# Two mixture-of-experts layers with multi-head attention between them

A Trainium2 kernel in Tile, and a series of changes to it. Each change is traced through the code, then its result is given.

Layer 0 normalizes, routes and scatters the tokens to 32 experts, and its results reach `ys` in DRAM, where row `K` of each token holds the residual plus the shared expert. Projections then build `kT` and `v`, and attention walks 8 blocks of 512 queries, 4 head groups and 32 key tiles, 1024 steps in all. Layer 1's routing of each finished block but the last, with the shared expert for blocks 0 to 2, is a generator, `both`, which `front` advances one piece at a time at chosen steps of the next block. Block inputs rotate through two slots of tag `x`. `tc.manual_schedule(engines=ORDERED)` keeps PE, Activation, DVE and SP in code order, while Tile adds the waits for data and for slots.

## The inputs

The reference program's inputs, by name, type and shape:

~~~text
L0_attn_x: float32 [1, 4096, 256]
L0_attn_qkv_w: float32 [768, 256]
L0_attn_qkv_b: float32 [768]
L0_attn_proj_w: float32 [256, 256]
L0_attn_proj_b: float32 [256]
L0_ffn_Wg: float32 [256, 32]
L0_ffn_W1: float32 [32, 256, 128]
L0_ffn_W2: float32 [32, 128, 256]
L0_ffn_W3: float32 [32, 256, 128]
L0_ffn_Ws1: float32 [256, 256]
L0_ffn_Ws2: float32 [256, 256]
L0_ffn_Ws3: float32 [256, 256]
~~~

## The kernel

This version passes the check below. Parts that the changes do not touch are left out, as marked.

~~~python
from contextlib import ExitStack
import concourse.bass as bass
import concourse.tile as tile
from concourse import mybir
from concourse._compat import with_exitstack
from concourse.bass_isa import ReduceOp
from concourse.masks import make_identity, make_upper_triangular
F32 = mybir.dt.float32
I32 = mybir.dt.int32
U32 = mybir.dt.uint32
AF = mybir.ActivationFunctionType
ALU = mybir.AluOpType
AX = mybir.AxisListType
PSUM = bass.MemoryType.PSUM
DRAM = bass.MemoryType.DRAM
P = 128
T = 4096
D = 256
NT = T // P
NC = D // P
EPS = 1e-5
NH = 16
HD = 16
HP = 32
NG = NH * HP // P
HG = NH // NG
HV = HD + 1
QB = 512
QT = QB // P
NQB = T // QB
SCALE = 0.25
SAFE = 60.0
E = 32
K = 4
H = 128
HS = 256
CAP = 4 * T * K // E
S0 = 512
LOW = 256
BO = 128
NOV = 24
NOVMAX = 112
NSLOT = E * S0 + NOVMAX * BO
CLEARED = E * S0 + NOV * BO
LATER = (3, 4, 5, 6)
PIECES = 24
RW = D + 2 * K
KR = K + 1
BIG = float(1 << 20)
ORDERED = {getattr(mybir.EngineType, n) for n in ("PE", "Activation", "DVE", "SP")}
@with_exitstack
def kernel_body(
    ctx: ExitStack,
    tc: tile.TileContext,
    x: bass.AP,
    wqkv: bass.AP,
    bqk: bass.AP,
    bv: bass.AP,
    wproj: bass.AP,
    bproj: bass.AP,
    wg: bass.AP,
    wexp: bass.AP,
    ws13: bass.AP,
    ws2: bass.AP,
    out: bass.AP,
):
    nc = tc.nc
    const = ctx.enter_context(tc.tile_pool(name="const", bufs=1))
    dram = ctx.enter_context(tc.tile_pool(name="dram", bufs=1, space=DRAM))
    x_in = x.rearrange("b (t p) d -> p (b t) d", p=P)
    x_out = out.rearrange("b (t p) d -> p (b t) d", p=P)
    xgs = [dram.tile([NSLOT + P, RW], F32, name=f"xg{i}") for i in range(2)]
    ys = dram.tile([NSLOT + T * KR, D], F32, name="ys")
    by_token = ys[NSLOT:, :].rearrange("(t p k) d -> p t k d", p=P, k=KR)
    x1 = dram.tile([T, D], F32, name="x1")
    x1_at = x1[:].rearrange("(t p) d -> p t d", p=P)
    xTd = dram.tile([len(LATER), P, NC * QB], F32, name="xTd")
    qd = dram.tile([NQB, NG // 2, 2 * HG, HV, QB], F32, name="qd")
    ident = const.tile([P, P], F32, name="ident")
    make_identity(nc, ident[:])
    before = const.tile([P, P], F32, name="before")
    make_upper_triangular(nc, before[:], val=1.0, diag=False)
    ones = const.tile([P, P], F32, name="ones")
    nc.gpsimd.memset(ones[:], 1.0)
    def iota(name, shape, pattern, base, step):
        t = const.tile(shape, F32, name=name)
        nc.gpsimd.iota(
            t[:], pattern, base=base, channel_multiplier=step, allow_small_or_imprecise_dtypes=True
        )
        return t
# ... lines 91 to 95 left out
    first = const.tile([P, E], F32, name="first")
    nc.vector.tensor_scalar(first[:], iota_e[:], float(S0), None, ALU.mult)
    zeros = const.tile([P, RW], F32, name="zeros")
    nc.vector.memset(zeros[:], 0.0)
    wg_sb = const.tile([P, NC, E], F32, name="wg_sb")
    nc.scalar.dma_start(wg_sb[:], wg.rearrange("(c p) e -> p c e", p=P))
    ws13_sb = const.tile([P, NC, 2 * HS], F32, name="ws13_sb")
    nc.scalar.dma_start(ws13_sb[:], ws13.rearrange("(c p) h -> p c h", p=P))
    ws2_sb = const.tile([P, HS // P, D], F32, name="ws2_sb")
    nc.scalar.dma_start(ws2_sb[:], ws2.rearrange("(c p) d -> p c d", p=P))
    wproj_sb = const.tile([P, NG // 2, D], F32, name="wproj_sb")
# ... lines 107 to 113 left out
    bqk_sb = const.tile([P, 2 * NG], F32, name="bqk_sb")
    nc.scalar.dma_start(bqk_sb[:], bqk)
    def normalize(pool, xt, xn, n, on_act=False):
        mv = pool.tile([P, n, 2], F32, tag="mv", name="mv")
        for i in range(n):
            st = pool.tile([P, 6], F32, tag="st", name="st")
            nc.vector.bn_stats(st[:], xt[:, i, :])
            nc.vector.bn_aggr(mv[:, i, :], st[:])
        ve = pool.tile([P, n], F32, tag="ve", name="ve")
        nc.vector.tensor_scalar(ve[:], mv[:, :, 1], EPS, None, ALU.add)
        r = pool.tile([P, n], F32, tag="r", name="r")
        r2 = pool.tile([P, n], F32, tag="r2", name="r2")
        nc.vector.tensor_scalar(
            r2[:].bitcast(I32), ve[:].bitcast(I32), 1, None, ALU.arith_shift_right
        )
        nc.vector.tensor_scalar(
            r[:].bitcast(I32), r2[:].bitcast(I32), -1.0, float(0x5F3759DF), ALU.mult, ALU.add
        )
        for _ in range(3):
            nc.vector.scalar_tensor_tensor(r2[:], r[:], -0.5, r[:], ALU.mult, ALU.mult)
            nc.vector.tensor_mul(r2[:], r2[:], ve[:])
            nc.vector.scalar_tensor_tensor(r[:], r2[:], 1.5, r[:], ALU.add, ALU.mult)
        yield
        if on_act:
            nc.vector.scalar_tensor_tensor(r2[:], mv[:, :, 0], -1.0, r[:], ALU.mult, ALU.mult)
        for i in range(n):
            if on_act:
                nc.scalar.activation(
                    xn[i], xt[:, i, :], AF.Identity, bias=r2[:, i : i + 1], scale=r[:, i : i + 1]
                )
            else:
                nc.vector.tensor_scalar(
                    xn[i], xt[:, i, :], mv[:, i, 0:1], r[:, i : i + 1], ALU.subtract, ALU.mult
                )
    def turned(pm, xn, n, xT, copy):
        for c in range(NC):
            for i0 in range(0, n, QT):
                tp = pm.tile([P, QB], F32, tag="m", name="tp")
                for i in range(QT):
                    nc.tensor.transpose(
                        tp[:, i * P : (i + 1) * P], xn[i0 + i][:, c * P : (c + 1) * P], ident[:]
                    )
                copy(xT[:, c, i0 * P : (i0 + QT) * P], tp[:])
                yield
    class Layer:
        def __init__(self, index, keep, n, copy):
            self.index, self.n, self.copy = index, n, copy
            self.xg = xgs[index]
            self.nch = NT // n
            self.wk = keep.tile([P, NT, K], F32, name=f"wk{index}")
            self.sidx = keep.tile([P, NT, K], I32, name=f"sidx{index}")
            for name, m in (("count", E), ("held", E), ("total", 1), ("shift", E)):
                t = keep.tile([P, m], F32, name=f"{name}{index}")
                nc.vector.memset(t[:], 0.0)
                setattr(self, name, t)
            self.given = keep.tile([P, 3, self.nch, E], F32, name=f"given{index}")
        def route(self, ch, xt, pool, pm):
            n, t0 = self.n, ch * self.n
            count, held, total, shift = self.count, self.held, self.total, self.shift
            chunk = slice(t0, t0 + n)
            shape = [P, n, E]
            def tile(shape, name, dtype=F32, bufs=1):
                return pool.tile(shape, dtype, tag=name, name=name, bufs=bufs)
            def over_e(a):
                return a.unsqueeze(2).to_broadcast(shape)
            def over_t(a):
                return a.unsqueeze(1).to_broadcast(shape)
            xr = tile([P, n, RW], "xr", bufs=3 if self.index == 0 else 2)
            xT = tile([P, NC, n * P], "xT", bufs=self.nch if self.index == 0 else 1)
            self.xT = xT
            rows = [xr[:, i, 0:D] for i in range(n)]
            yield from normalize(pool, xt, rows, n, on_act=self.index == 0)
            yield
            yield from turned(pm, rows, n, xT, self.copy)
            lg = pm.tile([P, n, E], F32, tag="m", name="lg")
            for t in range(n):
# ... lines 190 to 201 left out
            nc.scalar.activation(sc[:], sc[:], AF.Exp)
            yield
            den = tile([P, n], "den_e")
            nc.vector.tensor_reduce(den[:], sc[:], AX.X, ALU.add)
            nc.vector.reciprocal(den[:], den[:])
            nc.vector.tensor_tensor(sc[:], sc[:], over_e(den[:]), ALU.mult)
            top = tile([P, n, 8], "top")
            idx = tile([P, n, 8], "idx", U32)
            for t in range(n):
                nc.vector.max(top[:, t, :], sc[:, t, :])
                nc.vector.max_index(idx[:, t, :], top[:, t, :], sc[:, t, :])
            nc.vector.tensor_scalar(
                xr[:, :, D + K :], iota_y[:, :n, :], float(t0 * P * KR), None, ALU.add
            )
            idxf = xr[:, :, D : D + K]
            nc.vector.tensor_copy(idxf, idx[:, :, 0:K])
            yield
            hot = [tile(shape, f"hot{k}") for k in range(K)]
            mask = tile(shape, "mask")
# ... lines 221 to 226 left out
            nc.vector.tensor_add(mask[:], mask[:], hot[3][:])
            yield
            pos_ps = pm.tile([P, 2, n, E], F32, tag="m", name="pos_ps")
            for i, lhs in ((0, ones), (1, before)):
# ... lines 231 to 243 left out
            nc.vector.tensor_add(pos[:], cum[:, 0:n, :], pos_ps[:, 1])
            yield
            need = tile([P, E], "need")
            nc.vector.tensor_scalar(need[:], count[:], float(BO - 1 - S0), 0.0, ALU.add, ALU.max)
            needi = tile([P, E], "needi", I32)
            nc.vector.tensor_copy(needi[:], need[:])
            nc.vector.tensor_scalar(
# ... lines 251 to 270 left out
            over = tile(shape, "over")
            nc.vector.tensor_scalar(over[:], pos[:], float(CAP), BIG, ALU.is_ge, ALU.mult)
            nc.vector.tensor_tensor(over[:], over[:], over_t(first[:]), ALU.add)
            step = tile(shape, "step")
# ... lines 275 to 285 left out
            nc.vector.tensor_copy(held[:], need[:])
            yield
            slot = tile([P, n, K], "slot")
            for k in range(K):
                nc.vector.tensor_mul(hot[k][:], hot[k][:], pos[:])
                nc.vector.tensor_reduce(slot[:, :, k], hot[k][:], AX.X, ALU.add)
            beyond = tile([P, n, K], "beyond")
            nc.vector.tensor_scalar(beyond[:], slot[:], BIG, -BIG, ALU.is_ge, ALU.mult)
            nc.vector.tensor_add(self.sidx[:, chunk, :], slot[:], beyond[:])
            nc.vector.tensor_scalar(beyond[:], slot[:], BIG, 0.5, ALU.is_lt, ALU.mult)
            nc.vector.tensor_mul(self.wk[:, chunk, :], top[:, :, 0:K], beyond[:])
            group = f"scatter{self.index}"
            for t in range(n):
                for k in range(K):
                    ins = nc.gpsimd.indirect_dma_start(
                        out=self.xg[:],
                        out_offset=bass.IndirectOffsetOnAxis(
                            ap=self.sidx[:, t0 + t, k : k + 1], axis=0
                        ),
# ... lines 305 to 309 left out
            yield
        def shared(self, ch, xt, xT, pool, pm):
            nh = HS // P
            for i0 in range(0, self.n, QT):
                hT = pool.tile([P, nh, QB], F32, tag="shT", name="shT")
                for hc in range(nh):
                    u = pool.tile([P, QB], F32, tag="u", name="u")
                    for j in range(2):
                        ps = pm.tile([P, QB], F32, tag="m", name="sh_ps")
                        h0 = j * HS + hc * P
                        for c in range(NC):
                            nc.tensor.matmul(
                                ps[:],
                                ws13_sb[:, c, h0 : h0 + P],
                                xT[:, c, i0 * P : (i0 + QT) * P],
                                start=(c == 0),
                                stop=(c == NC - 1),
                            )
                        if j == 0:
                            th = pool.tile([P, QB], F32, tag="th", name="th")
                            nc.scalar.activation(th[:], ps[:], AF.Tanh, scale=0.5)
                            nc.vector.scalar_tensor_tensor(
                                u[:], th[:], 1.0, ps[:], ALU.add, ALU.mult
                            )
                        else:
                            nc.vector.tensor_mul(hT[:, hc, :], u[:], ps[:])
                        yield
                for i in range(0, QT, 2):
                    o = pm.tile([P, 2, D], F32, tag="m", name="so")
                    for j in range(2):
                        for hc in range(nh):
                            nc.tensor.matmul(
                                o[:, j, :],
                                hT[:, hc, (i + j) * P : (i + j + 1) * P],
                                ws2_sb[:, hc, :],
                                start=(hc == 0),
                                stop=(hc == nh - 1),
                            )
                    t = i0 + i
                    nc.vector.scalar_tensor_tensor(
                        xt[:, t : t + 2, :], o[:], 0.25, xt[:, t : t + 2, :], ALU.mult, ALU.add
                    )
                    yield
            t0 = ch * self.n
            nc.sync.dma_start(by_token[:, t0 : t0 + self.n, K, :], xt[:])
        def shared_half(self, xt, xT, t0, pool, pm, bufs=3):
            nh = HS // P
            made = []
            for hc in range(nh):
                pair = []
                for j in range(2):
                    ps = pm.tile([P, QB], F32, tag="m", name="sh_ps")
# ... lines 362 to 371 left out
                th = pool.tile([P, QB], F32, tag="th", name="th", bufs=2 * bufs - 2)
                nc.scalar.activation(th[:], pair[0][:], AF.Tanh, scale=0.5)
                made.append((th, *pair))
            yield
            hT = pool.tile([P, nh, QB], F32, tag="shT", name="shT", bufs=bufs)
            for hc, (th, h1, h3) in enumerate(made):
                u = pool.tile([P, QB], F32, tag="u", name="u")
                nc.vector.scalar_tensor_tensor(u[:], th[:], 1.0, h1[:], ALU.add, ALU.mult)
                nc.vector.tensor_mul(hT[:, hc, :], u[:], h3[:])
            yield
            for i in range(0, QT, 2):
                o = pm.tile([P, 2, D], F32, tag="m", name="so")
# ... lines 384 to 393 left out
                nc.vector.scalar_tensor_tensor(part, o[:], 0.25, part, ALU.mult, ALU.add)
            nc.sync.dma_start(by_token[:, t0 : t0 + QT, K, :], xt)
            yield
        def low(self, pool):
            least = pool.tile([P, 1], F32, name="least", bufs=1)
            nc.vector.tensor_reduce(least[:], self.count[:], AX.X, ALU.min)
            flag = pool.tile([P, 1], I32, name="low", bufs=1)
            nc.vector.tensor_scalar(flag[:], least[:], float(LOW), None, ALU.is_lt)
            return flag
        def clear_low(self, pool):
            n = LOW // P
            shape = [P, E, n]
            at = pool.tile(shape, F32, name="at", bufs=1)
            nc.gpsimd.iota(
                at[:],
                [[0, E], [P, n]],
                base=0,
# ... lines 411 to 413 left out
            row = pool.tile(shape, F32, name="low_row", bufs=1)
# ... lines 415 to 421 left out
            count = self.count[:].unsqueeze(2).to_broadcast(shape)
            nc.vector.tensor_tensor(at[:], at[:], count, ALU.is_lt)
            nc.vector.tensor_scalar(at[:], at[:], float(NSLOT), None, ALU.mult)
            nc.vector.tensor_add(row[:], row[:], at[:])
            away = pool.tile([P, 1], F32, name="low_away", bufs=1)
            nc.vector.tensor_scalar(away[:], iota_p[:], float(NSLOT), None, ALU.add)
            rowi = pool.tile([P, E * n], I32, name="low_rowi", bufs=1)
# ... lines 429 to 431 left out
            for i in range(E * n):
                nc.gpsimd.indirect_dma_start(
                    out=self.xg[:],
                    out_offset=bass.IndirectOffsetOnAxis(ap=rowi[:, i : i + 1], axis=0),
                    in_=zeros[:],
                    in_offset=None,
                )
        def experts(self, low=None):
            if low is not None:
                few = nc.values_load(low[0:1, 0:1], min_val=0, max_val=1)
                with tc.If(few > 0), tc.tile_pool(name="low", bufs=1) as pool:
                    self.clear_low(pool)
            with (
                tc.tile_pool(name=f"expert{self.index}", bufs=3, reuse_waits="tile") as pool,
                tc.tile_pool(name=f"ps_t{self.index}", bufs=2, space=PSUM) as ps_t,
                tc.tile_pool(name=f"ps_h{self.index}", bufs=4, space=PSUM) as ps_h,
                tc.tile_pool(name=f"ps_o{self.index}", bufs=2, space=PSUM) as ps_o,
# ... lines 449 to 462 left out
        def share_out(self, pool, pm, scratch):
            def tile(n, name, dtype=F32, pool=pool):
                name = f"{name}_{self.index}"
                return pool.tile([P, n], dtype, tag=name, name=name, bufs=1)
            self.wrow = tile(NOVMAX, "wrow", I32)
            self.eb = tile(NOVMAX, "eb")
            self.more = tile(1, "more", I32)
            nc.vector.tensor_scalar(self.more[:], self.total[:], float(NOV), None, ALU.is_gt)
            whole = tile(1, "whole", I32, scratch)
            nc.vector.tensor_copy(whole[:], iota_p[:])
            nc.vector.tensor_scalar(
# ... lines 474 to 482 left out
            for h in range(self.nch // nch):
                columns = tile(3, f"columns{h}")
                for i in range(3):
                    tp = pm.tile([P, P], F32, tag="m", name="given_ps")
# ... lines 487 to 493 left out
                nc.vector.tensor_scalar(member[:], iota_b[:], columns[:, 0:1], None, ALU.is_ge)
                nc.vector.tensor_scalar(inside[:], iota_b[:], end[:], None, ALU.is_lt)
                nc.vector.tensor_mul(member[:], member[:], inside[:])
                halves.append((member, columns))
            ps = pm.tile([P, NOVMAX], F32, tag="m", name="eb_ps")
# ... lines 499 to 511 left out
        def clear_rest(self, pool, ps_t, halves):
            nch = P // E
            taken = pool.tile([P, nch, E], F32, tag="taken", name="taken", bufs=1)
# ... lines 515 to 521 left out
            tp = ps_t.tile([P, P], F32, tag="tp", name="taken_ps")
            nc.tensor.transpose(tp[:], taken[:].rearrange("p c e -> p (c e)"), ident[:])
            ps = ps_t.tile([P, NOVMAX], F32, tag="tp", name="limit_ps")
            for h, (member, columns) in enumerate(halves):
                limit = pool.tile([P, 1], F32, tag="limit", name="limit", bufs=1)
# ... lines 527 to 534 left out
            full = pool.tile([P, NOVMAX], F32, tag="full", name="full", bufs=1)
            nc.vector.tensor_scalar(full[:], iota_b[:], float(BO), iota_p[:], ALU.mult, ALU.add)
            row = pool.tile([P, NOVMAX], F32, tag="row", name="row", bufs=1)
            nc.vector.tensor_scalar(row[:], full[:], float(E * S0), None, ALU.add)
            nc.vector.tensor_tensor(full[:], full[:], ps[:], ALU.is_lt)
            nc.vector.tensor_scalar(full[:], full[:], float(NSLOT), None, ALU.mult)
            nc.vector.tensor_add(row[:], row[:], full[:])
            away = pool.tile([P, 1], F32, tag="away", name="away", bufs=1)
            nc.vector.tensor_scalar(away[:], iota_p[:], float(NSLOT), None, ALU.add)
            rowi = pool.tile([P, NOVMAX], I32, tag="rowi", name="rowi", bufs=1)
            nc.vector.tensor_scalar(rowi[:], row[:], away[:], None, ALU.min)
            for b in range(NOV, NOVMAX):
                nc.gpsimd.indirect_dma_start(
                    out=self.xg[:],
                    out_offset=bass.IndirectOffsetOnAxis(ap=rowi[:, b : b + 1], axis=0),
                    in_=zeros[:],
                    in_offset=None,
# ... lines 552 to 554 left out
            def weights(i):
                if i < len(blocks):
                    made.append(self.load_weights(*blocks[i], pool))
            def rows(i):
                if i < len(blocks):
                    made[i].update(self.load_rows(*blocks[i], pool))
# ... lines 561 to 574 left out
        def load_weights(self, kind, i, pool):
            tag = "w" if kind == "expert" else "wb"
            w = pool.tile([P, 2 * NC * H + D], F32, tag=tag, name=tag, bufs=4)
            if kind == "expert":
                nc.sync.dma_start(w[:], wexp[i * P : (i + 1) * P, :])
            else:
                nc.gpsimd.indirect_dma_start(
                    out=w[:],
                    out_offset=None,
                    in_=wexp,
                    in_offset=bass.IndirectOffsetOnAxis(ap=self.wrow[:, i : i + 1], axis=0),
                )
            return {"w": w}
        def load_rows(self, kind, i, pool):
            if kind == "expert":
                n, r, e = S0 // P, i * S0, float(i)
            else:
                n, r, e = 1, E * S0 + i * BO, self.eb[:, i : i + 1]
            tag = "xb" if n > 1 else "xbb"
            xb = pool.tile([P, n, RW], F32, tag=tag, name=tag)
# ... lines 595 to 600 left out
        def turn(self, b, pool, ps_t):
            n, xb = b["n"], b["xb"]
            xT = pool.tile([P, NC, S0], F32, tag="xT", name="xT", bufs=2)
            for c in range(NC):
                tp = ps_t.tile([P, S0], F32, tag="tp", name="xbt_ps")
# ... lines 606 to 613 left out
            pair = pool.tile([P, S0 // P, K], F32, tag="pair", name="pair")
# ... lines 615 to 617 left out
            to = pool.tile([P, S0 // P], F32, tag="to", name="to")
            nc.vector.tensor_reduce(to[:, :n], pair[:, :n], AX.X, ALU.add)
            toi = pool.tile([P, S0 // P], I32, tag="toi", name="toi", bufs=12)
# ... lines 621 to 625 left out
        def first_half(self, b, pool, ps_h):
            w, xT, n = b["w"], b["xT"], b["n"]
            h = []
            for j in range(2):
                ps = ps_h.tile([P, S0], F32, tag="h", name="h")
# ... lines 631 to 639 left out
            s1 = pool.tile([P, S0], F32, tag="s1", name="s1", bufs=2)
            nc.scalar.activation(s1[:, : n * P], h[0][:, : n * P], AF.Silu)
            hT = pool.tile([P, S0], F32, tag="hT", name="hT", bufs=2)
            nc.vector.tensor_mul(hT[:, : n * P], s1[:, : n * P], h[1][:, : n * P])
            b["hT"] = hT
        def second_half(self, b, pool, ps_o):
            w2, hT, n = b["w"][:, 2 * NC * H :], b["hT"], b["n"]
            yb = pool.tile([P, S0 // P, D], F32, tag="yb", name="yb", bufs=6)
            group = f"send{self.index}"
            for i0 in range(0, n, 2):
                m = min(2, n - i0)
                o = ps_o.tile([P, 2, D], F32, tag="o", name="o")
# ... lines 652 to 668 left out
        def finished(self, pool, t, xt):
            y = pool.tile([P, KR, D], F32, tag="y", name="y")
            nc.sync.dma_start(y[:], by_token[:, t, :, :])
            self.add_up(y, t, xt)
        def add_up(self, y, t, xt):
            for k in range(K):
                nc.vector.scalar_tensor_tensor(
                    xt,
                    y[:, k, :],
                    self.wk[:, t, k : k + 1],
                    y[:, K, :] if k == 0 else xt,
                    ALU.mult,
                    ALU.add,
                )
    def first_front(layer, keep):
        n = layer.n
        with (
            tc.tile_pool(name="front", bufs=2) as pool,
            tc.tile_pool(name="ps_f", bufs=8, space=PSUM) as pm,
            tc.manual_schedule(engines=ORDERED),
        ):
            rows = 8
            zero = pool.tile([P, rows * RW], F32, name="zero", bufs=1)
            nc.vector.memset(zero[:], 0.0)
            nch = layer.nch
            xts = [
                pool.tile([P, n, D], F32, tag="x", name="xt", bufs=nch) for _ in range(nch)
            ]
            def load(ch, m):
                for i in range(0, n, m):
                    t = ch * n + i
                    nc.sync.dma_start(xts[ch][:, i : i + m, :], x_in[:, t : t + m, :])
# ... lines 701 to 719 left out
            def go_on(ch, pieces):
                for _ in range(pieces):
                    next(routes[ch])
            turns = NC * n // QT
            def norm(ch):
                go_on(ch, 2)
                xTs.append(layer.xT)
            def halves():
                for h in range(NT // QT):
                    ch, i = divmod(h, n // QT)
                    yield layer.shared_half(
                        xts[ch][:, i * QT : (i + 1) * QT, :],
                        xTs[ch][:, :, i * QB : (i + 1) * QB],
                        h * QT,
                        pool,
                        pm,
                    )
            half = halves()
            late = []
            def finish():
                while late:
                    next(late.pop(0))
# ... lines 742 to 770 left out
    def projections(layer, side):
        keep, kT, v = side
        norm = keep.tile([P, 2, NQB], F32, name="norm")
        sums = keep.tile([P, NC, NQB], F32, name="sums")
        with (
            tc.tile_pool(name="proj", bufs=2, reuse_waits="tile") as pool,
            tc.tile_pool(name="ps_p", bufs=8, space=PSUM) as pm,
            tc.manual_schedule(engines=ORDERED),
        ):
            wqk_sb = pool.tile([P, NC, 2, NG // 2, P], F32, name="wqk_sb", bufs=1)
# ... lines 781 to 791 left out
            bias_sb = pool.tile([P, 2, NG // 2], F32, name="bias_sb", bufs=1)
            swapped = pool.tile([P, 2 * NG], F32, name="swapped", bufs=1)
# ... lines 794 to 799 left out
            high_half = pool.tile([P, 1], F32, name="high_half", bufs=1)
# ... lines 801 to 805 left out
            one_row = pool.tile([P, 1], F32, name="one_row", bufs=1)
            nc.vector.tensor_scalar(one_row[:], behind[:], SCALE, None, ALU.mult)
            wv_sb = pool.tile([P, NC, NH, HD], F32, name="wv_sb", bufs=1)
# ... lines 809 to 815 left out
            bv_sb = pool.tile([1, NH, HD], F32, name="bv_sb", bufs=1)
            nc.scalar.dma_start(bv_sb[:], bv.rearrange("o (h r) -> o h r", r=HP)[:, :, :HD])
            bproj_sb = pool.tile([P, D], F32, name="bproj_sb", bufs=1)
            nc.scalar.dma_start(bproj_sb[:], bproj.to_broadcast([P, D]))
            nc.vector.memset(v[:, :, :, HD : HD + 1], 1.0)
            def fetch(t):
                y = pool.tile([P, KR, D], F32, tag="y", name="y", bufs=6)
                nc.sync.dma_start(y[:], by_token[:, t, :, :])
                return y
            ys_of = {}
            def begin(c):
                xt = pool.tile([P, QT, D], F32, tag="x", name="xt")
# ... lines 828 to 831 left out
                xn = pool.tile([P, QT, D], F32, tag="xn", name="xn")
# ... lines 833 to 840 left out
            def queries_or_keys(c, i, xT):
# ... lines 842 to 850 left out
                part = pool.tile([P, NG // 2, QB], F32, tag="q", name="q", bufs=3)
                for h in range(NG // 2):
                    ps = pm.tile([P, QB], F32, tag="m", name="qk_ps")
# ... lines 854 to 865 left out
                    sq = pool.tile([P, QB], F32, tag="sq", name="sq", bufs=NG)
# ... lines 867 to 876 left out
            def norms(c, i, squares):
                ps = pm.tile([P, QB], F32, tag="m", name="sq_ps")
                for h in range(NG // 2):
                    nc.tensor.matmul(
                        ps[h * 2 * HP : (h + 1) * 2 * HP, :],
                        of_half,
                        squares[h][:],
                        start=True,
                        stop=True,
                    )
                nc.vector.tensor_reduce(norm[:, i, c : c + 1], ps[:], AX.X, ALU.max)
            def values(c, xT):
                for t in range(0, QT, 2):
                    ps = pm.tile([P, 2, D], F32, tag="m", name="v_ps")
# ... lines 891 to 914 left out
            for c in range(NQB):
                xT = pool.tile([P, NC, QB], F32, tag="xT", name="xT")
                sums_of = iter([sums[:, cc, c : c + 1] for cc in range(NC)])
                for _ in turned(
# ... lines 919 to 922 left out
                    lambda out, ps: nc.scalar.activation(
                        out, ps, AF.Identity, accum_out=next(sums_of)
                    ),
                ):
                    pass
                q2 = queries_or_keys(c, 0, xT)
                if c + 1 < NQB:
# ... lines 930 to 935 left out
            most = small.tile([P, 3], F32, name="most")
            nc.vector.tensor_reduce(most[:, 0:2], norm[:], AX.X, ALU.max)
            mean_in = small.tile([P, NC], F32, name="mean_in")
            nc.vector.tensor_reduce(mean_in[:], sums[:], AX.X, ALU.add)
            nc.vector.tensor_scalar(mean_in[:], mean_in[:], 1.0 / T, None, ALU.mult)
            ps = pm.tile([P, NG // 2], F32, tag="m", name="kmean_ps")
# ... lines 942 to 950 left out
            mean = small.tile([P, NG // 2], F32, name="mean")
            nc.vector.tensor_add(mean[:], ps[:], bias_sb[:, 1, :])
            nc.vector.tensor_mul(mean[:], mean[:], mean[:])
            ps = pm.tile([P, 1], F32, tag="m", name="mean_ps")
# ... lines 955 to 963 left out
            bound = small.tile([P, 2], F32, name="bound")
# ... lines 965 to 968 left out
            top = small.tile([P, 2], F32, name="top")
            nc.gpsimd.partition_all_reduce(top[:], bound[:], P, ReduceOp.max)
            shift = small.tile([P, 1], F32, name="shift")
            nc.vector.tensor_scalar(shift[:], top[:, 0:1], -1.0, SAFE, ALU.mult, ALU.add)
            nc.vector.tensor_scalar(shift[:], shift[:], 0.0, -4 * SAFE, ALU.min, ALU.max)
            low = small.tile([P, 1], F32, name="low")
            nc.vector.tensor_sub(low[:], shift[:], top[:, 1:2])
            within = small.tile([P, 1], F32, name="within")
            nc.vector.tensor_scalar(within[:], low[:], -SAFE, None, ALU.is_ge)
            flag = small.tile([P, 1], I32, name="flag")
# ... lines 979 to 982 left out
    def read_queries(q, b, g):
        for j in range(HG):
            nc.sync.dma_start(q[j * HP : j * HP + HV, :], qd[b, g // 2, 2 * j + g % 2])
    def take_maxima(kT):
        with (
            tc.tile_pool(name="maxima", bufs=2, reuse_waits="tile") as pool,
            tc.tile_pool(name="ps_x", bufs=3, space=PSUM) as ps_x,
        ):
            for b in range(NQB):
                for g in range(NG):
                    q = pool.tile([P, QB], F32, tag="q", name="q")
                    nc.vector.memset(q[:], 0.0)
                    read_queries(q, b, g)
                    most = pool.tile([P, QB], F32, tag="most", name="most")
                    for t in range(QT):
                        neg = pool.tile([P, P], F32, tag="neg", name="neg")
                        nc.gpsimd.memset(neg[:], 0.0)
                        for j in range(HG):
                            rows = slice(j * HP, (j + 1) * HP)
                            part = pool.tile([P, NQB // 2], F32, tag="part", name="part")
                            for i in range(NQB // 2):
                                ps = ps_x.tile([P, 2, QB], F32, tag="s", name="max_ps")
# ... lines 1005 to 1020 left out
                        tp = ps_x.tile([P, P], F32, tag="m", name="neg_ps", bufs=1)
# ... lines 1022 to 1029 left out
    class Banks:
        RING = 6
        def __init__(self, pool):
            self.all = pool.tile([P, self.RING + 2, QB], F32, name="banks")
            self.next = 0
            self.turn = 0
            self.over = False
            self.lent = 0
        def acc(self):
            return self.all[:, self.RING + self.turn, :]
        def other(self):
            return self.RING + 1 - self.turn
        def tile(self, shape, dtype, tag, name):
            self.lent = 1
            if self.over:
                self.next = (self.next + 1) % (self.RING + 2)
            bank = self.all[:, self.next if self.over else self.other(), :]
            n = 1
            for m in shape[1:]:
                n *= m
            names = "abcd"[: len(shape) - 1]
            sizes = dict(zip(names, shape[1:]))
            return bank[:, :n].rearrange(f"p ({' '.join(names)}) -> p {' '.join(names)}", **sizes)
        def scores(self):
            n = HG
            banks, runs = [], []
            if not self.lent:
                banks.append(self.other())
                runs.append([0])
                n -= 1
            self.lent = max(0, self.lent - 1)
            ring = [(self.next + i) % self.RING for i in range(n)]
            self.next = (self.next + n) % self.RING
            for i, k in enumerate(ring):
                banks.append(k)
                if i >= 2 and len(runs[-1]) == 1 and k == ring[i - 1] + 1:
                    runs[-1].append(len(banks) - 1)
                else:
                    runs.append([len(banks) - 1])
            return banks, runs
    def attention(layer, kT, v, shift, keep):
# ... lines 1071 to 1073 left out
        with (
            tc.tile_pool(name="attend", bufs=2, reuse_waits="tile") as pool,
            tc.tile_pool(name="ps_a", bufs=1, space=PSUM) as ps_a,
            tc.manual_schedule(engines=ORDERED),
        ):
            pm = Banks(ps_a)
            nc.vector.memset(pm.all[:, Banks.RING :, :], 0.0)
            q_tiles = [pool.tile([P, QB], F32, name=f"q{i}", bufs=1) for i in range(3)]
            for q in q_tiles:
                nc.vector.memset(q[:], 0.0)
            def load_queries(b, g):
                q = q_tiles[(b * NG + g) % 3]
                read_queries(q, b, g)
                qs[b, g] = q
            def shift_queries(b, g):
                q = qs[b, g]
                nc.vector.tensor_scalar(q[:], q[:], shift[:], None, ALU.add)
            def load_x(b):
                xs[b] = pool.tile([P, QT, D], F32, tag="x", name="xq")
                nc.sync.dma_start(xs[b][:], x1_at[:, b * QT : (b + 1) * QT, :])
            def scores(b, g, t):
                banks, runs = pm.scores()
                q = qs[b, g]
                for j in range(HG):
                    rows = slice(j * HP, (j + 1) * HP)
                    nc.tensor.matmul(
                        pm.all[:, banks[j], :],
                        kT[rows, g, t * P : (t + 1) * P],
                        q[rows, :],
                        start=True,
                        stop=True,
                    )
                ex = pool.tile([P, HG, QB], F32, tag="ex", name="ex", bufs=3)
                for run in runs:
                    i, k, n = run[0], banks[run[0]], len(run)
                    nc.scalar.activation(
                        ex[:, i : i + n, :], pm.all[:, k : k + n, :], AF.Exp, scale=SCALE
                    )
                return ex
# ... lines 1113 to 1128 left out
            def divide(n, b, g, acc):
                o = pool.tile([P, QB], F32, tag="o", name="o")
                nc.vector.tensor_copy(o[:], acc)
                den = pool.tile([P, QB], F32, tag="den", name="den", bufs=1)
                nc.vector.stream_shuffle(den[:], o[:], [HD] * HP)
                nc.vector.reciprocal(den[:], den[:])
                if g % 2 == 0:
                    both = pool.tile([P, QB], F32, tag="both", name="both", bufs=3)
# ... lines 1137 to 1139 left out
                    )
                else:
                    both = outs[b, g // 2]
                    nc.vector.scalar_tensor_tensor(
# ... lines 1144 to 1146 left out
                    nc.vector.tensor_add(both[:], both[:], den[:])
                if g == NG - 1 and b < NQB - 1:
                    for i in range(0, QT, 2):
                        at(n + 5 + i, lambda i=i: project_out(b, i))
                    free = [
                        m
                        for m in range(n + 9, n + 1 + NG * NT)
                        if 3 <= (m - n - 1) % NT <= 24 and (m - n - 1) % 3 == 0
                    ]
                    for m, f in zip(free, front(b)):
                        at(m, f)
            def at(n, f):
                later.setdefault(n, []).append(f)
            def front(b):
                made = {}
                def piece():
                    if "it" not in made:
                        made["it"] = both()
                    next(made["it"], None)
                def both():
                    xt = xs[b]
                    yield from layer.route(b, xt, pool, pm)
                    if b not in LATER:
                        yield from layer.shared(b, xt, layer.xT, pool, pm)
                    elif b < NQB - 2:
                        nc.sync.dma_start(x1_at[:, b * QT : (b + 1) * QT, :], xt[:])
                        nc.sync.dma_start(
                            xTd[b - LATER[0]], layer.xT[:].rearrange("p c q -> p (c q)")
                        )
                return [piece] * PIECES
            def project_out(b, i):
                pr = pm.tile([P, 2, D], F32, tag="m", name="pr_ps")
# ... lines 1179 to 1192 left out
            for i in range(CLEARED // P):
                at(
                    i + 1,
                    lambda i=i: nc.sync.dma_start(
                        xgs[1][i * P : (i + 1) * P, :], zeros[:]
                    ),
                )
            at(0, lambda: nc.vector.memset(zeros[:], 0.0))
            for n, (b, g, t) in enumerate(steps):
                if t == 0 and n + NT < len(steps):
                    nb, ng, _ = steps[n + NT]
                    at(n + 2, lambda nb=nb, ng=ng: load_queries(nb, ng))
                    at(n + 11, lambda nb=nb, ng=ng: shift_queries(nb, ng))
                    if ng == 0:
                        at(n + 2, lambda nb=nb: load_x(nb))
            ahead = 2
            parts = {n: scores(*steps[n]) for n in range(ahead)}
# ... lines 1210 to 1220 left out
            def half(b, xt, xT):
                halves[b] = layer.shared_half(xt, xT, b * QT, pool, pm, bufs=2)
            half(last - 1, xs[last - 1][:], layer.xT)
            for b in LATER[:-1]:
                both = pool.tile([P, HG, QB], F32, tag="ex", name="ex", bufs=3)
# ... lines 1226 to 1231 left out
            def go_on(b, pieces=1):
                for _ in range(pieces):
                    next(halves[b])
            go_on(last - 1, 2)
            for i in range(0, QT, 2):
                project_out(last, i)
            route = layer.route(last, xs[last], pool, pm)
            next(route)
            next(route)
            go_on(last - 1)
            go_on(LATER[0])
            for _ in range(NC + 1):
                next(route)
            go_on(LATER[0])
            go_on(LATER[1])
            for _ in range(3):
                next(route)
            go_on(LATER[0])
            for _ in range(2):
                next(route)
# ... lines 1252 to 1259 left out
    of_head = const.tile([P, HG, HP // HG], F32, name="of_head")
# ... lines 1261 to 1271 left out
    of_both = const.tile([P, 2, HG, HP // HG], F32, name="of_both")
# ... lines 1273 to 1284 left out
    rows = const.tile([P, HG], F32, name="rows")
# ... lines 1286 to 1295 left out
    behind = const.tile([P, 1], F32, name="behind")
    nc.vector.tensor_reduce(behind[:], rows[:], AX.X, ALU.add)
    low_half = const.tile([P, 1], F32, name="low_half")
    nc.vector.tensor_reduce(low_half[:], of_head[:, :, 0], AX.X, ALU.add)
    with tc.tile_pool(name="keep0", bufs=1) as keep:
# ... lines 1301 to 1303 left out
        side = ctx.enter_context(tc.tile_pool(name="side", bufs=1, side="right"))
        with tc.tile_pool(name="kv", bufs=1, side="right", reuse_waits="tile") as kv:
            kT = kv.tile([P, NG, T], F32, name="kT")
            v = kv.tile([P, NT, NH, HV], F32, name="v")
# ... lines 1308 to 1314 left out
    with (
        tc.tile_pool(name="last", bufs=6, reuse_waits="tile") as pool,
        tc.manual_schedule(engines=ORDERED),
    ):
        ready = []
        for t in range(NT):
            xt = pool.tile([P, D], F32, tag="x", name="xt")
# ... lines 1322 to 1327 left out
_OUTS = [((1, T, D), "float32")]
def _laid_out(np, i):
# ... lines 1330 to 1336 left out
    def by_partition(a):
        return a.reshape(E, NC, P, H).transpose(0, 2, 1, 3).reshape(E, P, NC * H)
    return {
# ... lines 1340 to 1346 left out
        "wexp": np.concatenate(
            [by_partition(i["L0_ffn_W1"]), by_partition(i["L0_ffn_W3"]), i["L0_ffn_W2"]], axis=2
        ).reshape(E * P, 2 * NC * H + D),
        "ws13": np.concatenate([i["L0_ffn_Ws1"], i["L0_ffn_Ws3"]], axis=1),
        "ws2": i["L0_ffn_Ws2"],
    }
def kernel(**inputs):
# ... lines 1354 to 1361 left out
    for name, a in laid_out.items():
        a = _np.ascontiguousarray(a)
        arrays[f"in_{name}_dram"] = a
        args.append(
            nc.dram_tensor(
                f"in_{name}_dram", a.shape, _mybir.dt.from_np(a.dtype), kind="ExternalInput"
            ).ap()
        )
    for i, (shape, dtype) in enumerate(_OUTS):
        dt = _mybir.dt.from_np(_np.dtype(dtype))
        args.append(nc.dram_tensor(f"out_{i}_dram", shape, dt, kind="ExternalOutput").ap())
# ... lines 1373 to 1378 left out
~~~

## The check

Each version is built for the chip and then run in the instruction-level simulator with its race detector on. The run must end, and the outputs must be finite and agree with the reference within bounds. A version can fail by a data race (a PSUM bank conflict among them), a semaphore race, a deadlock, NaN or inf, wrong values, a read of memory that it has not written, or a refusal by the build. The simulator fills memory that was never written with NaN and refuses most reads of bytes that still belong to an earlier tile. Tile gives a tile its slot at its first write; tiles of one tag take their slots in the order in which the code first writes them, while other ready work may be reordered; a deadlock over slots is found when the kernel is built.

## Change 1, to the kernel above

~~~diff
--- before.py
+++ after.py
@@ -43,7 +43,7 @@
 NSLOT = E * S0 + NOVMAX * BO
 CLEARED = E * S0 + NOV * BO
 LATER = (3, 4, 5, 6)
-PIECES = 24
+PIECES = 28
 RW = D + 2 * K
 KR = K + 1
 BIG = float(1 << 20)
@@ -291,22 +291,33 @@
                 nc.vector.tensor_reduce(slot[:, :, k], hot[k][:], AX.X, ALU.add)
             beyond = tile([P, n, K], "beyond")
             nc.vector.tensor_scalar(beyond[:], slot[:], BIG, -BIG, ALU.is_ge, ALU.mult)
-            nc.vector.tensor_add(self.sidx[:, chunk, :], slot[:], beyond[:])
-            nc.vector.tensor_scalar(beyond[:], slot[:], BIG, 0.5, ALU.is_lt, ALU.mult)
-            nc.vector.tensor_mul(self.wk[:, chunk, :], top[:, :, 0:K], beyond[:])
+            kept = tile([P, n, K], "kept")
+            nc.vector.tensor_scalar(kept[:], slot[:], BIG, 0.5, ALU.is_lt, ALU.mult)
+            nc.vector.tensor_mul(self.wk[:, chunk, :], top[:, :, 0:K], kept[:])
+            if self.index == 0:
+                nc.vector.tensor_add(self.sidx[:, chunk, :], slot[:], beyond[:])
+            else:
+                nc.vector.tensor_add(slot[:], slot[:], beyond[:])
             group = f"scatter{self.index}"
             for t in range(n):
+                rows = self.sidx[:, t0 + t, :]
+                if self.index > 0:
+                    at = pool.tile([P, K], I32, tag="at", name="at", bufs=2 * QT)
+                    nc.vector.tensor_copy(at[:], slot[:, t, :])
+                    rows = at[:]
                 for k in range(K):
                     ins = nc.gpsimd.indirect_dma_start(
                         out=self.xg[:],
                         out_offset=bass.IndirectOffsetOnAxis(
-                            ap=self.sidx[:, t0 + t, k : k + 1], axis=0
+                            ap=rows[:, k : k + 1], axis=0
                         ),
                         in_=xr[:, t, :],
                         in_offset=None,
                     ).ins
                     tc.declare_no_dep(ins, group=group, reason="rows of their own")
                     tc.add_to_no_dep_group(group, ins)
+                if self.index > 0:
+                    yield
             yield
         def shared(self, ch, xt, xT, pool, pm):
             nh = HS // P
@@ -1247,8 +1258,8 @@
             for _ in range(3):
                 next(route)
             go_on(LATER[0])
-            for _ in range(2):
-                next(route)
+            for _ in route:
+                pass
             half(last, xs[last][:], layer.xT)
             rest = [*LATER[1:-1], last]
             go_on(rest[0])
~~~

In layer 1 the scatter row indices go tile by tile into rotating `at` tiles instead of `sidx`, with a yield after each tile, `PIECES` at 28 and the last route run out. Two things are to be checked: whether each `at` tile keeps its indices until its scatters have read them, and whether every access to an `xq` tile precedes, in `SP` order, the `load_x` that reuses its slot.

A block fills four `at` tiles out of eight slots (`bufs=2 * QT`). Each is written by `nc.vector.tensor_copy(at[:], slot[:, t, :])` and read by the four scatters after it. `tc.add_to_no_dep_group(group, ins)` takes in scatters only, so each still waits for its copy, and a ninth copy waits for the first tile's readers. The indices survive.

Layer 1's `route` shows ten yields plus four new ones, and `shared` shows 4 + 2 before its `by_token` store. With 20 yields ahead of it, the store needs call 21 of `piece`. Counted from `n + 1`, `free` gives offsets 9 to 24 (6 steps), 36 to 54 (7) and 69 to 87 (7), so call 21 falls at 99. `load_x` for block b + 2 is queued 30 steps before that block, at offset 98.

At `load_x(2)` blocks 0 and 1 hold both slots of tag `x`. The load waits for block 0's store, which stands behind it on `SP`, and block 1's store stands further back. Neither slot can come free, so the build meets a deadlock.

Verdict: it deadlocks.

Result: the version deadlocked.

~~~text
DeadlockException: Deadlock detected!
Tile xq_22679 (needed by I-22680, InstDMACopy from kernel.py::1104) is waiting for a slot of tag 'x' of pool 'attend' (bufs=2); all of that tag's slots are held by xq_19426, xq_20788.
If the tiles on a line above must be live at the same time, raise bufs= for their tag or give some of them another tag.
  line 1384, in kernel: with _tile.TileContext(nc) as tc:
~~~

## Change 2, to the kernel above

~~~diff
--- before.py
+++ after.py
@@ -43,7 +43,7 @@
 NSLOT = E * S0 + NOVMAX * BO
 CLEARED = E * S0 + NOV * BO
 LATER = (3, 4, 5, 6)
-PIECES = 24
+PIECES = 28
 RW = D + 2 * K
 KR = K + 1
 BIG = float(1 << 20)
@@ -291,11 +291,17 @@
                 nc.vector.tensor_reduce(slot[:, :, k], hot[k][:], AX.X, ALU.add)
             beyond = tile([P, n, K], "beyond")
             nc.vector.tensor_scalar(beyond[:], slot[:], BIG, -BIG, ALU.is_ge, ALU.mult)
-            nc.vector.tensor_add(self.sidx[:, chunk, :], slot[:], beyond[:])
-            nc.vector.tensor_scalar(beyond[:], slot[:], BIG, 0.5, ALU.is_lt, ALU.mult)
-            nc.vector.tensor_mul(self.wk[:, chunk, :], top[:, :, 0:K], beyond[:])
+            kept = tile([P, n, K], "kept")
+            nc.vector.tensor_scalar(kept[:], slot[:], BIG, 0.5, ALU.is_lt, ALU.mult)
+            nc.vector.tensor_mul(self.wk[:, chunk, :], top[:, :, 0:K], kept[:])
+            if self.index == 0:
+                nc.vector.tensor_add(self.sidx[:, chunk, :], slot[:], beyond[:])
+            else:
+                nc.vector.tensor_add(slot[:], slot[:], beyond[:])
             group = f"scatter{self.index}"
             for t in range(n):
+                if self.index > 0:
+                    nc.vector.tensor_copy(self.sidx[:, t0 + t, :], slot[:, t, :])
                 for k in range(K):
                     ins = nc.gpsimd.indirect_dma_start(
                         out=self.xg[:],
@@ -307,6 +313,8 @@
                     ).ins
                     tc.declare_no_dep(ins, group=group, reason="rows of their own")
                     tc.add_to_no_dep_group(group, ins)
+                if self.index > 0:
+                    yield
             yield
         def shared(self, ch, xt, xT, pool, pm):
             nh = HS // P
@@ -1247,8 +1255,8 @@
             for _ in range(3):
                 next(route)
             go_on(LATER[0])
-            for _ in range(2):
-                next(route)
+            for _ in route:
+                pass
             half(last, xs[last][:], layer.xT)
             rest = [*LATER[1:-1], last]
             go_on(rest[0])
~~~

In layer 1 the conversion of `slot` into `sidx` is split per tile, with a yield after each tile's scatters, `PIECES` at 28 and the last route run out. Two things are to be checked: whether `shared`'s `by_token` store of an `xq` tile precedes, in `SP` order, the `load_x` that reuses its slot, and whether each scatter waits for the copy that writes its `sidx` columns.

The yield inside `for t in range(n)` runs four times in layer 1, beside the ten yields `route` already shows. `shared` yields four times after its `ws13_sb` matmuls and twice after its `ws2_sb` matmuls, and only then issues `nc.sync.dma_start(by_token[:, t0 : t0 + self.n, K, :], xt[:])`. That is 20 yields, so the store belongs to call 21. The first three windows of `free` hold 6 + 7 + 7 = 20 steps and end at offset 87; call 21 lands on 99. `load_x(b + 2)` sits at 128 - 30 = 98.

For b = 0 the load finds both `x` slots held, by blocks 0 and 1. The Trainium skill's page "DMA: Bandwidth & Descriptors" says the issuing sequencer makes a DMA's wait before dispatch. `SP`, kept in code order, therefore stops at the load; block 0's store is behind it, and so is block 1's. The load waits for a slot, the slot for the store, the store for the load.

Each scatter follows the copy into its `sidx` columns, and the copy is outside the scatter group, so that wait is kept. The version deadlocks.

Verdict: it deadlocks.

Result: the version deadlocked.

~~~text
DeadlockException: Deadlock detected!
Tile xq_22675 (needed by I-22676, InstDMACopy from kernel.py::1101) is waiting for a slot of tag 'x' of pool 'attend' (bufs=2); all of that tag's slots are held by xq_19426, xq_20788.
If the tiles on a line above must be live at the same time, raise bufs= for their tag or give some of them another tag.
  line 1381, in kernel: with _tile.TileContext(nc) as tc:
~~~

## Change 3, to the kernel above

~~~diff
--- before.py
+++ after.py
@@ -291,22 +291,31 @@
                 nc.vector.tensor_reduce(slot[:, :, k], hot[k][:], AX.X, ALU.add)
             beyond = tile([P, n, K], "beyond")
             nc.vector.tensor_scalar(beyond[:], slot[:], BIG, -BIG, ALU.is_ge, ALU.mult)
-            nc.vector.tensor_add(self.sidx[:, chunk, :], slot[:], beyond[:])
-            nc.vector.tensor_scalar(beyond[:], slot[:], BIG, 0.5, ALU.is_lt, ALU.mult)
-            nc.vector.tensor_mul(self.wk[:, chunk, :], top[:, :, 0:K], beyond[:])
+            kept = tile([P, n, K], "kept")
+            nc.vector.tensor_scalar(kept[:], slot[:], BIG, 0.5, ALU.is_lt, ALU.mult)
+            nc.vector.tensor_mul(self.wk[:, chunk, :], top[:, :, 0:K], kept[:])
+            if self.index == 0:
+                nc.vector.tensor_add(self.sidx[:, chunk, :], slot[:], beyond[:])
+            else:
+                nc.vector.tensor_add(slot[:], slot[:], beyond[:])
             group = f"scatter{self.index}"
+            m = K if self.index == 0 else 2
             for t in range(n):
+                to = self.sidx[:, t0 + t, :]
                 for k in range(K):
+                    if self.index > 0 and k % m == 0:
+                        to = pool.tile([P, K], I32, tag="to", name="to", bufs=4 * QT)
+                        nc.vector.tensor_copy(to[:, k : k + m], slot[:, t, k : k + m])
                     ins = nc.gpsimd.indirect_dma_start(
                         out=self.xg[:],
-                        out_offset=bass.IndirectOffsetOnAxis(
-                            ap=self.sidx[:, t0 + t, k : k + 1], axis=0
-                        ),
+                        out_offset=bass.IndirectOffsetOnAxis(ap=to[:, k : k + 1], axis=0),
                         in_=xr[:, t, :],
                         in_offset=None,
                     ).ins
                     tc.declare_no_dep(ins, group=group, reason="rows of their own")
                     tc.add_to_no_dep_group(group, ins)
+                    if self.index > 0 and k % m == m - 1:
+                        yield
             yield
         def shared(self, ch, xt, xT, pool, pm):
             nh = HS // P
@@ -1203,7 +1212,7 @@
                     nb, ng, _ = steps[n + NT]
                     at(n + 2, lambda nb=nb, ng=ng: load_queries(nb, ng))
                     at(n + 11, lambda nb=nb, ng=ng: shift_queries(nb, ng))
-                    if ng == 0:
+                    if ng == 1 and nb > 0:
                         at(n + 2, lambda nb=nb: load_x(nb))
             ahead = 2
             parts = {n: scores(*steps[n]) for n in range(ahead)}
@@ -1247,8 +1256,8 @@
             for _ in range(3):
                 next(route)
             go_on(LATER[0])
-            for _ in range(2):
-                next(route)
+            for _ in route:
+                pass
             half(last, xs[last][:], layer.xT)
             rest = [*LATER[1:-1], last]
             go_on(rest[0])
~~~

Layer 1 scatters take indices from rotating `to` tiles filled two columns at a time, with a yield after each pair, and `load_x` moves to `ng == 1`. Two things are to be checked: whether every block's `xq` tile is loaded before `project_out` uses it, and whether the `PIECES` calls in `front` carry `both` through to its final store, `by_token` in `shared` included.

Under `ng == 1 and nb > 0` the loop variable is n = 128 nb, so `load_x(nb)` stands at step 128 nb + 2 for nb from 1 to 7. The old condition asked for the same seven blocks, since `n + NT` starts at 32. `project_out(b, i)` is queued from `n + 5`, where n closes block b, so from 128 b + 132. Every load stands ahead of its use.

Layer 1's `route` shows ten yields, and the yield under `k % m == m - 1` is taken twice for each of four tiles, eight more. `shared` yields 4 + 2 times before its `by_token` store. With 24 yields ahead of it the store needs a 25th `next`, but `front` returns `[piece] * PIECES`, which is 24 calls.

Blocks 0, 1 and 2, which are not in `LATER`, never issue that store. Both layers share `ys`, and layer 0's `shared_half` has already filled row `K` of every token. `add_up` therefore takes finite layer 0 values as the base of tokens 0 to 1535, and the output is wrong there.

Verdict: it gives wrong values.

Result: the version gave wrong values.

~~~text
output 0 (1, 4096, 256): relative error 2.433e-01 (under 2e-2 is asked for); farthest at (0, 4, 120): 0.02332703396677971 for -2.714099407196045
~~~

## Change 4, to the kernel above

~~~diff
--- before.py
+++ after.py
@@ -43,7 +43,7 @@
 NSLOT = E * S0 + NOVMAX * BO
 CLEARED = E * S0 + NOV * BO
 LATER = (3, 4, 5, 6)
-PIECES = 24
+PIECES = 28
 RW = D + 2 * K
 KR = K + 1
 BIG = float(1 << 20)
@@ -291,22 +291,31 @@
                 nc.vector.tensor_reduce(slot[:, :, k], hot[k][:], AX.X, ALU.add)
             beyond = tile([P, n, K], "beyond")
             nc.vector.tensor_scalar(beyond[:], slot[:], BIG, -BIG, ALU.is_ge, ALU.mult)
-            nc.vector.tensor_add(self.sidx[:, chunk, :], slot[:], beyond[:])
-            nc.vector.tensor_scalar(beyond[:], slot[:], BIG, 0.5, ALU.is_lt, ALU.mult)
-            nc.vector.tensor_mul(self.wk[:, chunk, :], top[:, :, 0:K], beyond[:])
+            kept = tile([P, n, K], "kept")
+            nc.vector.tensor_scalar(kept[:], slot[:], BIG, 0.5, ALU.is_lt, ALU.mult)
+            nc.vector.tensor_mul(self.wk[:, chunk, :], top[:, :, 0:K], kept[:])
+            if self.index == 0:
+                nc.vector.tensor_add(self.sidx[:, chunk, :], slot[:], beyond[:])
+            else:
+                nc.vector.tensor_add(slot[:], slot[:], beyond[:])
             group = f"scatter{self.index}"
+            m = K if self.index == 0 else 2
             for t in range(n):
+                to = self.sidx[:, t0 + t, :]
                 for k in range(K):
+                    if self.index > 0 and k % m == 0:
+                        to = pool.tile([P, K], I32, tag="to", name="to", bufs=4 * QT)
+                        nc.vector.tensor_copy(to[:, k : k + m], slot[:, t, k : k + m])
                     ins = nc.gpsimd.indirect_dma_start(
                         out=self.xg[:],
-                        out_offset=bass.IndirectOffsetOnAxis(
-                            ap=self.sidx[:, t0 + t, k : k + 1], axis=0
-                        ),
+                        out_offset=bass.IndirectOffsetOnAxis(ap=to[:, k : k + 1], axis=0),
                         in_=xr[:, t, :],
                         in_offset=None,
                     ).ins
                     tc.declare_no_dep(ins, group=group, reason="rows of their own")
                     tc.add_to_no_dep_group(group, ins)
+                    if self.index > 0 and k % m == m - 1:
+                        yield
             yield
         def shared(self, ch, xt, xT, pool, pm):
             nh = HS // P
@@ -1203,7 +1212,7 @@
                     nb, ng, _ = steps[n + NT]
                     at(n + 2, lambda nb=nb, ng=ng: load_queries(nb, ng))
                     at(n + 11, lambda nb=nb, ng=ng: shift_queries(nb, ng))
-                    if ng == 0:
+                    if ng == 1 and nb > 0:
                         at(n + 2, lambda nb=nb: load_x(nb))
             ahead = 2
             parts = {n: scores(*steps[n]) for n in range(ahead)}
@@ -1247,8 +1256,8 @@
             for _ in range(3):
                 next(route)
             go_on(LATER[0])
-            for _ in range(2):
-                next(route)
+            for _ in route:
+                pass
             half(last, xs[last][:], layer.xT)
             rest = [*LATER[1:-1], last]
             go_on(rest[0])
~~~

Layer 1 scatters take indices from rotating `to` tiles filled in column pairs with a yield after each, `PIECES` becomes 28, and `load_x` moves to `ng == 1`. Two things are to be checked: whether the steps listed in `free` suffice for `both` to reach its final store, and whether each `load_x` follows the slot's last earlier access and precedes `project_out` for its block.

`free` keeps the offsets from 8 to 127 that divide by 3 and lie at 3 to 24 modulo 32: 6 + 7 + 7 + 8 = 28 steps, one per piece. Layer 1's `route` shows ten yields, exactly what the 2 + 3 + 3 + 2 calls of `next(route)` consumed for the last block before this diff. The column pairs add 4 × 2 = 8 and `shared` adds 6. Call 25 issues the `by_token` store at offset 111, and in blocks 3 to 5 call 19 issues the `x1_at` store at 84. The steps suffice.

`load_x(b + 2)` now stands at step 128 (b + 2) + 2, offset 130 from the first step of block b + 1. `SP` keeps code order, so the stores at 111 or 84 go ahead of the load and the slot comes free without anything behind it. Block 6's tile is wanted after the loop, but the final load, block 7's, takes block 5's slot.

`project_out(b, i)` begins at 128 b + 132, well after the load at 128 b + 2. The loop still covers blocks 1 to 7, as under `ng == 0`. Each scatter reads a `to` column that the copy just before its pair wrote, and a copy into a reused `to` slot waits for that slot's earlier scatters.

Verdict: it passes the check.

Result: the version passed the check.

## Change 5, on top of change 4

~~~diff
--- before.py
+++ after.py
@@ -1212,7 +1212,7 @@
                     nb, ng, _ = steps[n + NT]
                     at(n + 2, lambda nb=nb, ng=ng: load_queries(nb, ng))
                     at(n + 11, lambda nb=nb, ng=ng: shift_queries(nb, ng))
-                    if ng == 1 and nb > 0:
+                    if ng == 0:
                         at(n + 2, lambda nb=nb: load_x(nb))
             ahead = 2
             parts = {n: scores(*steps[n]) for n in range(ahead)}
~~~

The request for a block's `xq` tile through `load_x` moves from the `ng == 1` condition, with `nb > 0`, to `ng == 0`, one head group earlier. Two things are to be checked: whether each `load_x` follows, in `SP` order, the last `by_token` or `x1_at` store from the tile whose slot it takes, and whether every block's `xq` tile is loaded before `project_out` adds to it.

With `ng == 0`, `n + NT` is the first step of block nb, so `load_x(nb)` moves from step 128 nb + 2 to 128 nb - 30. For nb = b + 2 that is offset 98 of block b + 1, where `front(b)` is still running. `route` shows 10 + 8 yields and `shared` 6, so the `by_token` store is in call 25. `free` has 20 steps up to offset 87, then 99, 102, 105, 108 and 111: the store stands at 111. The `x1_at` stores of blocks 3 to 5 come in call 19, at 84, ahead of the load.

Block 0 uses `shared`. At step 226 `load_x(2)` needs a slot of tag `x`, and both are held, by blocks 0 and 1. Block 0's store is at step 239 and block 1's a block later, both behind the load on `SP`, which `ORDERED` keeps in code order. The load needs a slot, the slot needs the store, and the store needs `SP` past the load.

`project_out(b, i)` starts at 128 b + 132, so each load does stand before it in the code. The circle over slots closes first, and the build ends in a deadlock.

Verdict: it deadlocks.

Result: the version deadlocked.

~~~text
DeadlockException: Deadlock detected!
Tile xq_22666 (needed by I-22667, InstDMACopy from kernel.py::1102) is waiting for a slot of tag 'x' of pool 'attend' (bufs=2); all of that tag's slots are held by xq_19426, xq_20788.
If the tiles on a line above must be live at the same time, raise bufs= for their tag or give some of them another tag.
  line 1382, in kernel: with _tile.TileContext(nc) as tc:
~~~
